# A change to a kernel

A Trainium2 kernel in Tile. Each change is traced through the code before it is run; then its result is given, and at the end why.

## The inputs

From the reference program:

~~~python
kernel_name = 'mk_gnn_preln_d1_gnn_r8_1a4c0d'
_drawn_inputs = setup_inputs
def setup_inputs(seed: int=0):
    np.random.seed(seed)
    _w = jnp.asarray
    def _rec_inputs():
        import jax
        import jax.numpy as jnp
        _gk = jax.random.key(seed)
        x = -0.0005121 + 1.001 * jax.random.normal(jax.random.fold_in(_gk, 1), (6250, 64), jnp.float32)
        _s = jax.random.randint(jax.random.fold_in(_gk, 2), (100000,), 0, 6250, jnp.int32)
        _d = jax.random.randint(jax.random.fold_in(_gk, 3), (100000,), 0, 6250, jnp.int32)
        _loop = jnp.arange(6250, dtype=jnp.int32)
        src = jnp.concatenate([_s, _d, _loop])
        dst = jnp.concatenate([_d, _s, _loop])
        _o = jnp.argsort(dst, stable=True)
        src = src[_o]
        dst = dst[_o]
        edge_attr_64 = -8.16379e-05 + 0.999858 * jax.random.normal(jax.random.fold_in(_gk, 12), (206250, 64), jnp.float32)
        return (x, src, dst, edge_attr_64)
    x, src, dst, edge_attr_64 = _rec_inputs()
    def _L0_gnn_setup():
        import jax, jax.numpy as jnp
        import numpy as np
        N_NODES = 6250
        N_EDGES = 200000
        HID = 64
        key = jax.random.key(seed)
        ks = jax.random.split(key, 8)
        node_feat = jax.random.normal(ks[0], (N_NODES, HID), dtype=jnp.float32)
        edge_feat = jax.random.normal(ks[1], (N_EDGES, HID), dtype=jnp.float32)
        src = jax.random.randint(ks[2], (N_EDGES,), 0, N_NODES, dtype=jnp.int32)
        dst = jax.random.randint(ks[3], (N_EDGES,), 0, N_NODES, dtype=jnp.int32)
        s1 = 1.0 / np.sqrt(HID)
        s2 = 1.0 / np.sqrt(2 * HID)
        W1 = jax.random.uniform(ks[4], (HID, 2 * HID), jnp.float32, -s1, s1)
        b1 = jax.random.uniform(ks[5], (2 * HID,), jnp.float32, -s1, s1)
        W2 = jax.random.uniform(ks[6], (2 * HID, HID), jnp.float32, -s2, s2)
        b2 = jax.random.uniform(ks[7], (HID,), jnp.float32, -s2, s2)
        return {'node_feat': node_feat, 'edge_feat': edge_feat, 'src': src, 'dst': dst, 'W1': W1, 'b1': b1, 'W2': W2, 'b2': b2}
    _L0_gnn_all = _L0_gnn_setup()
    _L0_gnn_in = {k: v for k, v in _L0_gnn_all.items() if k in ('W1', 'b1', 'W2', 'b2')}
    del _L0_gnn_all
    return {'x': x, 'src': src, 'dst': dst, 'edge_attr_64': edge_attr_64, 'L0_gnn_W1': _L0_gnn_in['W1'], 'L0_gnn_b1': _L0_gnn_in['b1'], 'L0_gnn_W2': _L0_gnn_in['W2'], 'L0_gnn_b2': _L0_gnn_in['b2']}
def setup_inputs(seed=0):
    import zlib
    import numpy as np
    out = dict(_drawn_inputs(seed))
    spreads = {}
    factors = {'L0_gnn_b1': 7.07, 'L0_gnn_b2': 3.761}
    for name, (base, spread) in spreads.items():
        noise = np.random.default_rng([zlib.crc32(name.encode()), seed]).standard_normal(out[name].shape)
        drawn = base * np.exp(spread * noise) if base else spread * noise
        out[name] = jnp.asarray(drawn.astype(out[name].dtype))
    for name, factor in factors.items():
        out[name] = (out[name] * factor).astype(out[name].dtype)
    return out
~~~

## The kernel

This version passes the check below. Parts that the changes do not touch are left out, as marked.

~~~python
import struct
from contextlib import ExitStack
import concourse.bass as bass
import concourse.tile as tile
from concourse import mybir
from concourse.bass import ds
from concourse.masks import make_identity
from concourse._compat import with_exitstack
F32 = mybir.dt.float32
BF16 = mybir.dt.bfloat16
I32 = mybir.dt.int32
I16 = mybir.dt.int16
U8 = mybir.dt.uint8
F8 = mybir.dt.float8e5
F32R = mybir.dt.float32r
AF = mybir.ActivationFunctionType
OP = mybir.AluOpType
AX = mybir.AxisListType
PSUM = bass.MemoryType.PSUM
P = 128
N = 6250
E = 206250
D = 64
HID = 128
EPS = 1e-5
NP = 126
J = 8
G = -(-E // (P * J))
GN = 256
GB = 2
W = 42
CN = 42
JQ = 4
JP = 3
CT = JQ * JP
CE = CT * P
CQ = JP * P
QS = (0, 9, 20, 24)
WQ = 18
QP = 32
assert WQ <= QP and JQ * QP == 128 and QS[-1] + WQ == CN
WR = 64
WR_BITS = 6
ACOLS = N + W + WR
GP = 20
GA = G - GP
EA = GA * P * J
JL = 4
assert (E - (G - 1) * P * J) <= P * JL and J % JL == 0
HI = 49
LO_BITS = 7
DST_BITS = 13
V = 3
SLOTS = 127
NX = 14
BT = 84
BN = V * BT
NW = 23
SB = 3
ST = 6
STEPS = BT // ST
FRESH = 8
SC = ST * V
TURNS = (13, 8, 3)
TURN = ((0, "k"), (1, "0"), (2, "1"), (2, "v"), (3, "p"))
SPLITS = (10, 15, 17)
CLEARS = (61, 47, 33, 19, 18)
# ... lines 68 to 83 stand in the diff
WPC = 64
TILES = (NW - 1) * BT + BTL
NWIN = TILES - NX
NS = NWIN * V
IC = -(-NWIN // P)
PC = -(-IC // 2)
FAR = 16383
NC = NS // CN
CV = CN // V
assert NC * CN == NS and BN % CN == 0 and CV * V == CN and NX == CV
RC = P // JQ
NT = -(-NC // RC)
L1 = 256
NR = GN * P * J // L1 // P
Q1 = 64
QA = Q1 + P
assert Q1 % 32 == 0 and Q1 + 96 <= GA < QA
DUMP = N + 2
A8 = 8
WS = 4
WL = 2
WE = 4
MARK = 0x4300
DIGIT_BITS = 0x4200
ONE = 0x3c
TOP = 0x60
HOTS = 3
ROWS = 3
EB = 36
HT = 18
R = 7 * EB
assert EB % HT == 0 and HT % ST == 0 and 32 * WS == P and 32 * WL >= HI and STEPS % 2 == 0 and FRESH % 2 == 0
HEAD_US = 1.7
STEP_US = 1.04
GATHER_US = 2.0
WORDS_US = 1.7
LAND_US = 4.0
NEED_P = N - 31 * GP - 6
OPENING_US = 8.0
def four_bytes(byte):
    return struct.unpack("<f", bytes([byte] * 4))[0]
@with_exitstack
def gnn_kernel(ctx: ExitStack, tc: tile.TileContext, x, src_t, dst_t, dst_g, edge, w1, b1, w2, b2, out):
    nc = tc.nc
    start = [b * BN - (NX * V if b > SB else 0) for b in range(NW)] + [NS]
    while start[-1] < N:
        start.append(min(start[-1] + BN, N))
    NB = len(start) - 1
    pairs = [(start[b + 1] - start[b]) // 2 for b in range(NB)]
    assert max(pairs) == NP and 2 * sum(pairs) == N
    def nodes(b):
        return start[b + 1] - start[b]
    def columns_of_block(b):
        return BN if b < NW - 1 else BTL * V
    def block_of(n):
        b = min(n // STEPS, NW - 1)
        return b, n - b * STEPS
    consts = ctx.enter_context(tc.tile_pool(name="consts", bufs=1))
    dram = ctx.enter_context(tc.tile_pool(name="dram", bufs=1, space=bass.MemoryType.DRAM))
    ps = ctx.enter_context(tc.tile_pool(name="ps", bufs=2, space=PSUM))
    work = ctx.enter_context(tc.tile_pool(name="work", bufs=2))
    small = ctx.enter_context(tc.tile_pool(name="small", bufs=1))
    table = dram.tile([HI * P, D], F32, name="table")
    packed = dram.tile([QA * P * J, 1], I32, name="packed")
    packed_1 = dram.tile([(Q1 + 1) * P * J, 1], I32, name="packed_1")
    agg = consts.tile([P, ACOLS], F32, name="sums")
    h2 = consts.tile([P, HI, 2 * D], F32R, name="h2")
    kq = consts.tile([P, 2, R, 2, 2], BF16, name="kq")
    kv = consts.tile([P, R, 2, 2], BF16, name="kv")
    hotb = consts.tile([P, HOTS, HT, (WS + WL) * A8], I32, name="hotb")
    late = ctx.enter_context(tc.tile_pool(name="late", bufs=1))
    pools = [tc.tile_pool(name=n, bufs=1, reuse_waits="tile") for n in ("lists", "other")]
    pr = pools[0].__enter__()
    order = tc.manual_schedule()
    order.__enter__()
    firsts_i = small.tile([P, NR], I32, name="firsts_i")
    nc.sync.dma_start(firsts_i.unsqueeze(2), dst_g.rearrange("q h (r k) -> q (h r) k", k=L1)[:, :, 0:1])
    src = pr.tile([P, GA * J], I32, name="src")
    dstn = pr.tile([P, 2, P * J], I32, name="dstn")
    dst_rows = dst_g.rearrange("q h k -> (q h) k")
# ... lines 164 to 179 left out
    starts = small.tile([1, NT * RC], F32, name="starts")
# ... lines 181 to 213 left out
    for k, of in enumerate((1.0 - W, 0.5, WQ - 0.5)):
        nc.gpsimd.memset(edge_w[:, k:k + 1], of)
    needed = small.tile([1, GP], F32, name="needed")
    nc.gpsimd.iota(needed, pattern=[[31, GP]], base=NEED_P, channel_multiplier=0,
                   allow_small_or_imprecise_dtypes=True)
# ... lines 219 to 275 left out
    pf = ps.tile([P, IC], F32, tag="po", name="pf", bufs=1)
# ... lines 277 to 302 left out
        at = rows_at + i * L1 if i < 11 else squares_at + (i - 11) * L1
# ... lines 304 to 314 left out
    rel = consts.tile([P, NT * RC, JQ, JP], BF16, name="rel")
# ... lines 316 to 320 left out
    cols = small.tile([P, NT + 1], F32, name="cols")
    cols_i = small.tile([P, NT], I32, name="cols_i")
# ... lines 323 to 330 left out
    def chunk_rows(c0, c1):
        px = known.pop(("s", c0))
# ... lines 333 to 342 left out
    def chunk_columns(t0, t1, tag="po", bufs=1):
        px = ps.tile([P, NT + 1], F32, tag=tag, name="pcols", bufs=bufs)
        quarters = known.pop(("q", t0))
        rows = [(t, quarters[:, (t - t0) * RC:(t - t0 + 1) * RC, :]) for t in range(t0, t1)]
        if t0 == 0:
            rows.append((NT, row_n))
        for t, of in rows:
            nc.tensor.matmul(px[:, t:t + 1], of.rearrange("o c q -> o (c q)"), ones[0:1, 0:1], start=True, stop=True)
        known["t", t0] = px
    def chunk_index(t0, t1):
        px = known.pop(("t", t0))
        nc.vector.tensor_copy(cols_i[:, t0:t1], px[:, t0:t1])
        nc.vector.tensor_scalar(cols[:, t0:t1], px[:, t0:t1], -float(CN), float(CN * EA), op0=OP.mult, op1=OP.add)
        if t0 == 0:
            nc.vector.tensor_copy(cols[:, NT:], px[:, NT:])
# ... lines 358 to 362 left out
    def chunk_nodes(t):
        dst = dsts.pop(t)
        relq = dst.bitcast(F32)
        nc.vector.tensor_scalar(relq, dst, cols[:, NT:], float(CN * RC * t), op0=OP.subtract, op1=OP.subtract)
        nc.vector.scalar_tensor_tensor(relq, iota_q, cols[:, t:t + 1], relq, op0=OP.subtract, op1=OP.max)
        known["n", t] = relq
    def chunk_turn(t):
        relq = known.pop(("n", t)).rearrange("r (p k) -> r k p", k=JP)
        pt = ps.tile([P, JP, P], F32, tag="po", name="pdst", bufs=1)
# ... lines 372 to 378 left out
    for b in range(NW):
# ... lines 380 to 383 left out
    of_block = [[u for u, unit in enumerate(units) if unit[0] == b] for b in range(NW)]
# ... lines 385 to 395 left out
            feats[u][k] = work.tile([P, CT, D], F32, name="feat", bufs=FEATS)
# ... lines 397 to 410 left out
    def chunk_sum(u, c):
        _, _, n, i = units[u]
        at = (i * GB + c) * D
        for k in range(JP):
            for q in range(JQ):
                j = q * JP + k
                nc.tensor.matmul(bank[q * QP:q * QP + WQ, at:at + D], hot_of[u][:, c, j, :], feats[u][c][:, j, :],
                                 start=(k == 0), stop=(k == JP - 1))
        for k in range(c, c + 1 if c < n - 1 else GB):
            load_chunk(u + FEATS // GB, k)
    def take_sums(b):
        n = sum(units[u][2] for u in of_block[b]) * D
# ... lines 423 to 434 left out
    def chunk_place(u):
# ... lines 436 to 446 left out
    def add_sums():
        for g, pa in to_add:
            done_at[g] = max(made)
            to = agg[:, ds(bases.pop(g), W)]
# ... lines 451 to 458 left out
    def sum_group(g, tiles):
        b = g % GB
        pa = bank[:, 512 - GB * W:].rearrange("p (b w) -> p b w", b=GB)[:, b, :]
        hot = hot_g.pop(g)
# ... lines 463 to 468 left out
        to_add.append((g, sum_p))
# ... lines 470 to 489 left out
    def norm_var(k):
        h0, h1 = thirds[k]
        nc.vector.tensor_reduce(var[:, h0:h1], squares.pop(k), AX.X, OP.add)
# ... lines 493 to 508 left out
        at = squares_at + 4 * L1 + h0 * D
# ... lines 510 to 513 left out
    def split_lower(k):
        h0, h1 = thirds[k]
        nc.vector.tensor_tensor(h2[:, h0:h1, D:], xh[:, h0:h1], uppers.pop(k), op=OP.subtract)
# ... lines 517 to 560 left out
        part, of = slice(e * P * JL // J, (e + 1) * P * JL // J), slice((G - 1) * J + e * JL, (G - 1) * J + (e + 1) * JL)
# ... lines 562 to 579 left out
    def unpack(i0, n, p, base, checked):
        words = words_of.pop(i0)[:p, :n]
# ... lines 582 to 620 left out
    def turn_values(i, p):
        code = unpacked.pop(i)
        pw = ps.tile([P, 512], F32, tag="po", name="pw", bufs=1)[:, :2 * P].rearrange("s (i k) -> s i k", k=2)
# ... lines 624 to 632 left out
    def key_copies(i, q, cols):
        pk = turned["k", i] if q == 0 else turned.pop(("k", i))
        for a, n, at in in_ring(cols):
# ... lines 636 to 639 left out
    def value_powers(i, cols):
        pw = turned.pop(("v", i))
        for a, n, at in in_ring(cols):
# ... lines 643 to 667 left out
        pn = ps.tile([P, IC], F32, tag="po", name="pnext", bufs=1)
# ... lines 669 to 671 left out
    def second_flags():
        ends, pn = flags["ends"], flags.pop("next")
# ... lines 674 to 678 left out
        prk = ps.tile([P, IC], F32, tag="po", name="prk", bufs=1)
# ... lines 680 to 684 left out
    def second_picks():
        flag, ends, prk = flags["flag"], flags["ends"], flags.pop("rank")
        fl = small.tile([P, 4, IC], F32, name="fl")
        rank = fl[:, 0, :]
        of = fl[:, 1:4, :].rearrange("p a i -> p i a")
# ... lines 690 to 698 left out
        pick, of = flags["pick"], flags["of"]
        px = ps.tile([P, 3], F32, tag="po", name="pxn", bufs=1)
# ... lines 701 to 703 left out
    def second_found():
        px = flags.pop("found")
# ... lines 706 to 711 left out
    def second_turn():
        pn = ps.tile([P, NX], F32, tag="po", name="psecond", bufs=1)
        nc.tensor.matmul(pn[:1, :], flags.pop("nodes"), ident[:NX, :NX], start=True, stop=True)
        flags["turned"] = pn
    def second_nodes():
        nc.vector.tensor_scalar(second_n, flags.pop("turned")[:1, :], float(DUMP), float(DUMP), op0=OP.add, op1=OP.min)
    def second_fetch():
        queue.insert(0, (WORDS_US / 2, lambda: fetch_words(2 * PC, 1, NX, [flags.pop("i")[:, :]])))
# ... lines 720 to 724 left out
        over = ps.tile([P, 512], F32, tag="po", name="over", bufs=1)[:, :GP * J]
# ... lines 726 to 731 left out
        over = ps.tile([P, 512], F32, tag="po", name="over", bufs=1)[:, :m]
# ... lines 733 to 740 left out
        pb = ps.tile([P, 3], F32, tag="po", name="pb", bufs=1)
# ... lines 742 to 744 left out
    def limits_found():
        pb = known.pop("b")
# ... lines 747 to 758 left out
        at = work.tile([P, EB, 2, A8], BF16, name="at", bufs=1)
        of = work.tile([P, EB, 2, WE], BF16, name="of", bufs=1)
# ... lines 761 to 773 left out
        at, of = codes[j * HT // EB]
# ... lines 775 to 782 left out
    def count(n):
# ... lines 784 to 791 left out
        of = pc.bitcast(U8).rearrange("p (m h k) -> p h m k", h=WPC, k=4)
        for u, v, c in ring_runs(b, s * SC, s * SC + m * V):
            to = ring[:, :, c:c + v - u].rearrange("p h (m k) -> p h m k", k=V)
            u, v = u // V - s * ST, v // V - s * ST
            ends = (0, FIRST, own) if b < NW - 1 and s == STEPS - 2 else (0, own)
            for h, z in zip(ends, ends[1:]):
# ... lines 798 to 806 left out
    after = consts.tile([P, HI * D], F32, tag="x", name="after")
    XB = 4
    spare = {}
    at = [0]
# ... lines 811 to 814 left out
    kept = [(b, min(b + XB, NW), b // XB % 2) for b in range(0, NW, XB)] + [(NW, NB, 2)]
    xs = [cut(n * 2 * D)[:NP].rearrange("p (b k d) -> p b k d", b=n, k=2) for n in (XB, XB, NB - NW)]
# ... lines 817 to 821 left out
    hids.append(spare["by_node"][:, :BN])
    hots_p = [cut(J * W) for _ in range(GB)]
    hids.append(hots_p[0][:, :BN])
    spare["hotp"] = [a.rearrange("p (j w) -> p j w", j=J) for a in hots_p]
    SECONDS = [(SB + 1) * STEPS + FRESH + 1 + 4 * k for k in range(-(-NX // 2))]
    def add_products(b):
        pv = pvs.pop(b)
# ... lines 829 to 847 left out
        b0, b1, slot = kept[g]
        assert all(b in stored for k in range(g) if kept[k][2] == slot for b in range(*kept[k][:2]))
# ... lines 850 to 860 left out
        b0, b1, slot = kept[g]
# ... lines 862 to 868 left out
    def mlp_hidden(b, k=0):
        n = start[b + 1] - start[b]
        made[b >= NW] = start[b + 1]
# ... lines 872 to 877 left out
        po = ps.tile([P, 2, D], F32, tag="pc" if k else "po", name="po", bufs=2 if k else 1)
# ... lines 879 to 881 left out
    def mlp_add(b):
        assert b in biased
        y = xs_of[b][:pairs[b]]
        nc.vector.tensor_tensor(y, outs.pop(b)[:pairs[b]], y, op=OP.add)
# ... lines 886 to 898 left out
    def fetch_h(g):
        if g not in parts_of:
            load_h(g)
        for j in range(tiles_of(g)):
            queue.append((GATHER_US, lambda j=j: gather(
                parts_of[g][:, j, :], table[:, :], src_p[:, (g - GA) * J + j:(g - GA) * J + j + 1], OP.add)))
        queue.append((0.0, lambda: fetched.setdefault(g, pool[0])))
    fetched = {}
    def pool_until(us):
        while queue and pool[0] <= us:
            cost, f = queue.pop(0)
            pool[0] += cost
            f()
    def features_h(g):
        read_bases(g, 1)
        sum_group(g, parts_of.pop(g))
        if g + ROWS < G:
            fetch_h(g + ROWS)
    fetch_pair(0)
    for i in range(4, 11):
        fetch_row(i)
    seek(2, 2)
    norm_var(0)
    for i in range(11, IC):
        fetch_row(i)
    src_turn(1)
    norm_var(1)
    firstp = small.tile([1, GP], F32, name="firstp")
    nc.vector.tensor_copy(firstp, firstp_i[:, GA % 2:])
    pe = ps.tile([P, GP], F32, tag="po", name="pe", bufs=1)
    nc.tensor.matmul(pe, ones[0:1, :], firstp, start=True, stop=True)
    seek(4, 2)
    set_by_scalar(fixed[:, :, :WS * A8], four_bytes(ONE))
    seek(6, 1)
    nc.scalar.activation(row2, pe, AF.Copy)
    src_copy(1)
    for f in unpack_pair(0):
        f()
    turn(0, P, columns(0))
    place(2, 5)
    chunk_starts(0, 2 * RC, "pc", 2)
    norm_mean(2)
    norm_center(2)
    src_merge(1)
    everything = packed.rearrange("(q k) o -> q (k o)", k=P * J)
    nc.sync.dma_start(everything[Q1:], dstn[:, 1])
    nc.sync.dma_start(everything[:Q1], dstn[:Q1, 0])
    for g in range(GA, GA + 2):
        load_h(g)
    encode(0)
    rows_of_tiles(0)
    pools[0].__exit__(None, None, None)
    ring = ctx.enter_context(pools[1]).tile([P, HI, (STEPS + FRESH) * SC], F32R, name="ring")
    norm_var(2)
    seek(7, 4)
    norm_root()
    chunk_rows(0, 2 * RC)
    chunk_quarters(0, 2)
    rows_of_tiles(1)
    chunk_columns(0, 2, "pc", 2)
    chunk_index(0, 2)
    fetch_dst(0)
    fetch_dst(1)
    fetch_pair(2)
    seek(11, 2)
    norm_scale()
    for k in range(3):
        norm_h(k)
    src_hi = late.tile([P, GP * J], I32, tag="part", name="src_hi")
    table_rows(src_p, src_hi)
    load(0)
    for g in range(GA + 2, GA + ROWS):
        load_h(g)
    load(1)
    load(2)
    before = {
        2: [lambda: [fetch_h(g) for g in range(GA, GA + ROWS)], lambda: seek(13, 2)],
        5: [lambda: chunk_nodes(0)],
        6: [lambda: chunk_turn(0), lambda: place(7, 8)],
        18: [find_groups],
# ... lines 979 to 986 stand in the diff
    }
    for k, n in enumerate(CLEARS):
        before.setdefault(n, []).append(lambda k=k: clear(k, len(CLEARS)))
    for n in range(2 * RP):
        before.setdefault(106 + 14 * n, []).append(lambda n=n: inside_rel(n))
    for k in range(3):
        before.setdefault(SPLITS[k], []).append(lambda k=k: split_upper(k))
        before.setdefault(SPLITS[k] + 1, []).append(lambda k=k: split_lower(k))
    for n, f in zip(SECOND, (second_ends, second_flags, second_ranks, second_picks, second_words, second_found, second_fetch, second_turn, second_nodes)):
        before.setdefault(n, []).append(f)
    def deadline(c):
        return c // EB * EB // ST - EB // ST + AHEAD - 1
    turns = {}
    tops = {}
    def encoded(n):
        return ((n - AHEAD) * ST // EB + 2) * EB
    def unpack_later(n, f):
        fs = []
        before.setdefault(n, []).append(lambda: fs.extend(f()))
        for k in range(4):
            before.setdefault(n + k, []).append(lambda k=k: fs[k]())
    def turn_later(n, i, p, cols):
        for k, f in TURN:
            (turns if f in "kv" else tops).setdefault(n + k, []).append(
                {"k": lambda: turn_keys(i, p), "v": lambda: turn_values(i, p), "0": lambda: key_copies(i, 0, cols),
                 "1": lambda: key_copies(i, 1, cols), "p": lambda: value_powers(i, cols)}[f])
    for i in range(1, IC):
        c0, c1 = columns(i)[0][2], columns(i)[-1][2] + columns(i)[-1][1] - columns(i)[-1][0]
        n = min((n for n in range(deadline(c0) + 1 - TURN[-1][0]) if n % STEPS in (TURNS if i > 2 else (4 * i - 2,)) and c1 - R <= encoded(n)),
                key=lambda n: (i > 2 and TURNS.index(n % STEPS), -n))
        if i > 1 and i % 2 == 0:
            ahead = 9 if i > 2 else 4
            before.setdefault(max(n - 16 - ahead, 3), []).append(lambda i=i: i > 2 and queue.insert(
                0, (WORDS_US * 2, lambda: fetch_pair(i))))
            unpack_later(n - ahead, lambda i=i: unpack_pair(i))
        assert n <= (NW - 1) * STEPS + 7
        turn_later(n, i, P, columns(i))
    n = 27
    assert n + TURN[-1][0] <= deadline(SX)
    unpack_later(n - 4, lambda: unpack(2 * PC, 1, NX, second_b, NX))
    turn_later(n, 2 * PC, NX, [(0, NX, SX)])
    for t in range(1, NT):
        n = 78 + 14 * t
        before.setdefault(n, []).append(lambda t=t: t > 1 and queue.insert(0, (GATHER_US, lambda: fetch_dst(t))))
        n = 49 if t == 1 else 87 + 14 * t
        before.setdefault(n, []).append(lambda t=t: chunk_nodes(t))
        before.setdefault(n + 3, []).append(lambda t=t: chunk_turn(t))
    def clock(n):
        return n * HEAD_US if n < STEPS else STEPS * HEAD_US + (n - STEPS) * STEP_US
    for g in range(len(kept)):
        n = 40 + 4 * g if g < 2 else 94 if kept[g][2] == 2 else XB * g * STEPS + 10
        before.setdefault(n, []).append(lambda g=g: residual(g))
        before.setdefault(min(n + 12, NSTEP - 1), []).append(lambda g=g: add_b2(g))
# ... lines 1040 to 1045 stand in the diff
        for k, f in zip((0, late, late + 1, late + 2), (mlp_hidden, mlp_product, mlp_add, mlp_store)):
# ... lines 1047 to 1060 stand in the diff
        def f():
            add_sums()
            for m in range(NW + 1, NB):
                if (start[m + 1] + 30) * (E / N) <= upto * P * J and m not in queued:
                    queued.add(m)
                    ready.append(m)
        at_step(n, f)
    assert len(PART) == FRESH + 1
    for n in range(NSTEP):
        b, s = block_of(n)
        for f in tops.get(n, []) + before.get(n, []):
            f()
        if n % 2:
            count(n)
        if n % (HT // ST) == 0:
# ... lines 1076 to 1081 stand in the diff
            add_products(b - 1)
            if b - 1 > SB:
                ready.append(b - 1)
        if n in SECONDS:
            k = SECONDS.index(n)
            add_seconds(2 * k)
            if 2 * k + 2 >= NX:
                ready[:0] = range(SB + 1)
        if s in LAYERS and ready:
            mlp(ready.pop(0), n, LAYERS[s])
        for f in later.pop(n, []) + turns.pop(n, []):
            f()
        if n >= 3:
            if s in (GROUPS if b < NW - 1 else LAST_GROUPS) and h_next < G and fetched.get(h_next, 1e9) + LAND_US <= clock(n + 2):
                group_hot(h_next)
                at_step(n + 2, features_h, h_next)
                h_next += 1
                add_later(n + 5)
            if n == 3:
                pool[0] = clock(n - 1) + OPENING_US
            pool_until(clock(n) + LAND_US)
    pool_until(2 * NSTEP * STEP_US)
    for n in sorted(later):
        for f in later[n]:
            f()
    add_sums()
    b = NW - 1
    take_sums(b)
    ends = [m for m in range(NW + 1, NB) if m not in queued and
            (start[m + 1] + 30) * (E / N) <= h_next * P * J] + ready
    queued.update(ends)
    ends = sorted(ends + [m for m in range(NW, NB) if m not in queued])
    queued.update(ends)
    rest = range(h_next, G)
    for g in rest[:GB]:
        group_hot(g)
    def last_group(g):
        add_sums()
        if g >= h_next + GB:
            group_hot(g)
        features_h(g)
    early = len([m for m in ends if m < NW])
    assert all(m < NW for m in ends[:early])
    placed = [(lambda: [chunk_place(u) for u in of_block[b]], 0)]
    pieces = []
    for m in ends[:early]:
        pieces += [(lambda m=m: mlp_hidden(m, 0), 4)] + placed + [
            (lambda m=m: mlp_product(m, 0), 2), (lambda m=m: [mlp_add(m), mlp_store(m)], 0)]
        placed = []
    pieces += placed + [(lambda g=g: last_group(g), 3) for g in rest] + [(add_sums, 3)]
    for k, m in enumerate(ends[early:], 1):
        pieces += [(lambda k=k, m=m: mlp_hidden(m, k % 3), 8), (lambda k=k, m=m: mlp_product(m, k % 3), 0),
                   (lambda m=m: [mlp_add(m), mlp_store(m)], 0)]
    whole, done, past = max(HI, sum(n for _, n in pieces)), 0, 0
    for f, n in pieces:
        f()
        past += n
        products(b, done, HI * past // whole)
        done = HI * past // whole
    products(b, done, HI)
    add_products(b)
    k = (len(ends) - early + 1) % 3
    mlp_hidden(b, k)
    mlp_product(b, k)
    mlp_add(b)
    mlp_store(b)
    for g in range(GA, G):
        assert done_at[g] <= 31 * (g - GA) + NEED_P, (g, done_at[g], 31 * (g - GA) + NEED_P)
    order.__exit__(None, None, None)
    odd = nc.values_load(odd_i, min_val=0, max_val=4)
    with tc.If(odd > 0):
        nc.vector.memset(agg, 0.0)
        firsts_of = hotb[:, 0].rearrange("p i w -> p (i w)")[:, :G].bitcast(F32)
        bases_of = hotb[0:1, 1].rearrange("p i w -> p (i w)")[:, :G]
        top = small.tile([P, 2, 2], F32, name="top")
        dst4 = [work.tile([P, P * J // 2], I32, tag="feat", bufs=FEATS, name="dst4") for _ in range(4)]
        for k in range(4):
            nc.sync.dma_start(dst4[k], dst_g[:, k // 2, k % 2 * (P * J // 2):(k % 2 + 1) * (P * J // 2)])
        wides = [work.tile([1, G], dt, tag="hotf", name="wides") for dt in (F32, I32)]
        for which in (OP.min, OP.max):
# ... lines 1162 to 1167 left out
            pe2 = ps.tile([P, GN], F32, tag="po", name="pe2", bufs=1)
# ... lines 1169 to 1199 left out
                pr2 = ps.tile([D, WR], F32, tag="po", name="pr2", bufs=1)
# ... lines 1201 to 1212 left out
def kernel(x, src, dst, edge_attr_64, L0_gnn_W1, L0_gnn_b1, L0_gnn_W2, L0_gnn_b2):
# ... lines 1214 to 1237 left out
    args = [nc.dram_tensor(f"in_{k}", a.shape, mybir.dt.from_np(a.dtype), kind="ExternalInput").ap()
            for k, a in arrays.items()]
    args.append(nc.dram_tensor("out_y", (N, D), F32, kind="ExternalOutput").ap())
# ... lines 1241 to 1244 left out
~~~

## The check

Each version is built for the chip and then run in the instruction-level simulator with its race detector on. The run must end, and the outputs must be finite and agree with the reference within bounds. A version can fail by a data race, a semaphore race, a deadlock, NaN or inf, wrong values, a read of memory that it has not written, or a refusal by the build. The simulator fills memory that was never written with NaN and refuses most reads of bytes that still belong to an earlier tile. Tile gives a tile its slot at its first write; tiles of one tag take their slots in the order in which the code first writes them, while other ready work may be reordered; a deadlock over slots is found when the kernel is built.

## Change 1, to the kernel above

~~~diff
--- before.py
+++ after.py
@@ -68,16 +68,17 @@
 SECOND = (7, 8, 9, 10, 11, 13, 14, 20, 22)
 FIRST = 12
 PART = (0, 0, 12, 12, 24, 24, 36, 36, HI)
-CHUNKS = ((9, 9), (11, 11), (13, 13))
+EARLY_CHUNKS = ((9, 9), (11, 11), (13, 13))
+CHUNKS = ((7, 9), (9, 11), (13, 15))
 FEATS = 6
 FIRST_CHUNKS = ((9, 9), (11, 11), (15, 15))
 LAST_CHUNKS = ((5, 5), (9, 9))
-HOT_AT = (3, 6, 10)
-TAKE = (4, 0)
-PLACE = (6, 3)
-GROUPS = (1, 3)
+HOT_AT = (3, 5, 10)
+TAKE = (4, 0, 2)
+PLACE = (6, 3, 5)
+GROUPS = (1, 7)
 LAST_GROUPS = (1, 5)
-LAYERS = {11: 2, 5: 2}
+LAYERS = {11: 2, 7: 2}
 BY_VECTOR = 24
 BTL = 56
 PAIR = 2 * ST
@@ -979,8 +980,8 @@
         87: [lambda: chunk_starts(2 * RC, NC)],
         89: [lambda: chunk_rows(2 * RC, NC)],
         90: [lambda: chunk_quarters(2, NT)],
-        93: [lambda: chunk_columns(2, NT)],
-        95: [lambda: chunk_index(2, NT)],
+        92: [lambda: chunk_columns(2, NT)],
+        93: [lambda: chunk_index(2, NT)],
         100: [lambda: outside(0), lambda: outside(1)],
         (NW - 1) * STEPS + 2: [limits],
         (NW - 1) * STEPS + 4: [limits_found],
@@ -1040,6 +1041,7 @@
     ready = []
     queued = set()
     later = {}
+    soon = {}
     def at_step(step, f, *a):
         later.setdefault(step, []).append(lambda: f(*a))
     def mlp(m, n, late):
@@ -1047,14 +1049,18 @@
             at_step(n + k, f, m)
     for b in range(NW):
         n = b * STEPS
-        for u, at_c, at_h in zip(of_block[b], FIRST_CHUNKS if b == 0 else CHUNKS if b < NW - 1 else LAST_CHUNKS, HOT_AT):
+        for u, at_c, at_h in zip(of_block[b], FIRST_CHUNKS if b == 0 else EARLY_CHUNKS if b == 1 else CHUNKS if b < NW - 1 else LAST_CHUNKS, HOT_AT):
             at_step(n + (at_c[0] - 2 if b == 0 else at_h), chunk_hot, u)
             for c in range(units[u][2]):
-                at_step(n + at_c[c], chunk_sum, u, c)
+                k = at_c[c]
+                when = later
+                if 1 < b < NW - 1:
+                    when = soon if k in (7, STEPS + 1) else turns if (k, c) == (9, 0) else later
+                when.setdefault(n + k, []).append(lambda u=u, c=c: chunk_sum(u, c))
         if b < NW - 1:
-            at_step(n + STEPS + TAKE[b > 0], take_sums, b)
+            at_step(n + STEPS + TAKE[min(b, 2)], take_sums, b)
             for u in of_block[b]:
-                at_step(n + STEPS + PLACE[b > 0], chunk_place, u)
+                at_step(n + STEPS + PLACE[min(b, 2)], chunk_place, u)
     h_next = GA
     def add_later(n):
         upto = h_next
@@ -1076,6 +1082,8 @@
             rows_of_tiles(n // (HT // ST) + 1)
         if n % (EB // ST) == AHEAD and n // (EB // ST) * EB + EB < TILES:
             encode(n // (EB // ST) + 1)
+        for f in soon.pop(n, []):
+            f()
         if b and 1 <= s < FRESH:
             products(b - 1, PART[s], PART[s + 1])
         if b and s == FRESH:
~~~

### Trace

1. The diff, hunk by hunk.
 - `CHUNKS` splits each unit's two chunk sums over two steps; the old value is kept as `EARLY_CHUNKS`. `HOT_AT`, `TAKE`, `PLACE`, `GROUPS` and `LAYERS` move. Touched: PSUM `bank`, the `hot_of` and `feat` tiles, `agg`, PSUM tag `po`.
 - `chunk_columns(2, NT)` and `chunk_index(2, NT)` move from 93/95 to 92/93: tag `po`, `cols`, `cols_i`.
 - `soon = {}` is new.
 - The block loop spreads `chunk_sum` over `soon`, `turns` and `later`; `TAKE` and `PLACE` are indexed by `min(b, 2)`.
 - The step loop runs `soon` just before `products`.

2. Constants. `STEPS` = 84 // 6 = 14. A full block has 252 // 42 = 6 chunks, so three units of two; the last has 168 // 42 = 4, so two units. `NS` = 5670 and `NC` = 135, so one block has 5 chunks (22·6 + 4 = 136, less one). `TAKE` and `PLACE` have three entries and index at most 2. `soon` and `turns` exist before the loop, and lambdas bind `u` and `c` as defaults.

3. Order of the sums for b = 2 (n = 28). u0c0 is at 35 in `soon`. At 37, u0c1 is in `later` and u1c0 in `turns`. Then u1c1 at 39, u2c0 at 41, u2c1 at 43 in `soon`. Does step 37 keep u0c1 first? `later.pop(n, []) + turns.pop(n, [])` puts it first. Each sum calls `load_chunk(u + FEATS // GB, k)` for its own c, so the `feat` allocation order stays u0c0, u0c1, u1c0 and so on. The one-chunk unit has `c < n - 1` false and loads both k, as written. The six `feat` slots are each asked for after the matmuls of the sum just issued.

4. Is `bank` taken complete and before overwrite? u2c1 of block b runs at step 1 of block b+1, `take_sums` at step 2, and the next u0c0 at step 7. For b = 21, u2c1 is at 309, the take at 310 and the last block's first sum at 313. Block 1 keeps take 0 with sums ended at 13; block 0 keeps 4 after its sum at 15. Columns `(i * GB + c) * D` end at 384, below 428 where `pa` begins. That closes.

5. Accumulation flags. Group features move to step 9 (7 + 2), the step of u0c1 and u1c0. Could one start clear another open group's bits? The Trainium skill's PSUM page says a first matmul clears bits over the bank and written quadrants, and leaves data. Each `chunk_sum` runs start to stop within one call, its four q in separate quadrants. `sum_group` is also one call; its matmuls are left out. Finished data survives cleared bits. Splitting c over steps falls between complete groups, not inside one.

6. Hot tiles. Unit 1's hot moves from 6 to 5, unit 0's last use stays 9, and unit 2's hot is at 10. Unit 1 ends at 11, unit 2 at 15, and the next unit 0 hot is at 17. At most two are live. In the last block step 5 lists u0's two sums before u1's `chunk_hot`, by append order. Is `rel` ready for the earlier hot? Chunk 32 is in block 5, unit 1, hot at 75; `chunk_turn(1)` is at 52. Chunk 64 is in block 10, unit 2, hot at 150; turn at 118.

7. Tag `po` has one buffer, and `manual_schedule` keeps code order, so a tile begun while an older one still has a later reader is the deadlock risk. `mlp_product` writes `po` at layer + 2 and `mlp_add` reads it at + 3. For layer 7 that is `later` 9 to `later` 10. `turn_values` runs in `turns` at steps 1, 5 or 10, read by `value_powers` in `tops` at 2, 6 or 11. At step 10 `mlp_add` is in `later`, ahead of `turns`. `inside_rel` is at step 8, outside 9 to 10. `chunk_turn` is at step 6.

8. Around 92: ready fills with blocks 0..3 at 89, where no layer remains, so block 0 starts at 91, with its product at 93 and add at 94. `chunk_columns` writes at `before` 92 and `chunk_index` reads at `before` 93, ahead of `later` 93. With the old 93/95 the product would have come between them; the move removes that. A `turn_values` in `turns` 94 would follow `mlp_add`. `chunk_quarters` at 90 precedes 92, and the first new `cols` use, `chunk_nodes(2)`, is at 115. The `limits` tile lives from step 2 to 4 of the last block; an add from layer 11 ends at step 0.

9. Layer order and build assertions. Starts: block 0 at 91, 1 at 95, 2 at 105, 3 at 109, 5 at 119, 6 at 123, 7 at 133, 8 at 137. `residual(2)` at 122 needs blocks 0..3 stored: block 3 is stored at 113. `residual(3)` at 178 needs 4..7: 7 is stored at 137. `add_b2(2)` at 134 precedes block 8's add at 140. `chunk_place` at step 5 still precedes `add_products` at 8 and `ready`.

10. Does moving groups to (1, 7) starve the tail? After the loop `pool_until` runs once, so a gather queued afterwards would never issue; group 201 must be queued by `features_h(198)` inside the loop. Gathers cost 16 µs a group. Group 198, the 17th, is fetched near 11.4 + 272 + about 27 = 310 µs; adding 4 allows n of about 291, so slot 295 serves it, features at 297. Later slots 301 and 309 remain, and three groups of lookahead cover the longest gap of 8 steps. Group 201 is queued in time.

11. The tail. Group 199 may go at 309, features 311, add at 314; then `ready` gets m = 24 since (6174 + 30)·33 = 204732 ≤ 200·1024. Layer 7 at 315 then starts it, with product 317. Its add at 318 and store at 319 are past the ten last steps, but `for n in sorted(later)` runs them before anything else takes `po`. Is `done_at` still met? For g = 200, 6174 ≤ 5624 + 31·18 = 6182; g = 201 is looser. Block 25 (6250) comes after all groups.

12. Group adds: `add_later` gives steps 6 and 12, after features at 3 and 9. The `g % GB` region is reused only two groups later. The bodies of `take_sums`, `chunk_place` and `mlp_hidden` are partly left out; at step 5 no printed `po` tile is open when the place runs.

13. Weighing: no fault was met. The riskiest access is the single `po` slot at 92 to 94 and at 9 to 10, closed by `later.pop(n, []) + turns.pop(n, [])` and the 92/93 move. Remaining doubt is in omitted slot counts. The forecast is a pass.

Verdict before the run: it passes the check (chance of passing: 83 in 100).

### Result

The version passed the check. It also gave the right result on a Trainium2 chip.

## Why change 1 passed

A near version deadlocked:

~~~text
DeadlockException: Deadlock detected!
Tile po_2815 (needed by I-2816, InstMatmult from kernel.py::881) is waiting for a slot of tag 'po' (without tag= or offset=, a tile's tag is its name) of pool 'ps' (bufs=1); all of that tag's slots are held by pcols_2781.
Tile feat_2835 (needed by I-2836, InstDMACopy from kernel.py::398) is waiting for a slot of tag 'feat' (without tag= or offset=, a tile's tag is its name) of pool 'work' (bufs=6); all of that tag's slots are held by feat_2456, feat_2503, feat_2543, feat_2580, feat_2753, feat_2813.
If the tiles on a line above must be live at the same time, raise bufs= for their tag or give some of them another tag.
[cut]
~~~

From that version to this one:

~~~diff
--- before.py
+++ after.py
@@ -981,6 +981,6 @@
         89: [lambda: chunk_rows(2 * RC, NC)],
         90: [lambda: chunk_quarters(2, NT)],
-        93: [lambda: chunk_columns(2, NT)],
-        95: [lambda: chunk_index(2, NT)],
+        92: [lambda: chunk_columns(2, NT)],
+        93: [lambda: chunk_index(2, NT)],
         100: [lambda: outside(0), lambda: outside(1)],
         (NW - 1) * STEPS + 2: [limits],
~~~

The tight place is tag `po` in pool `ps`, one slot under `bufs=1`. `LAYERS = {11: 2, 7: 2}` moves the layer of block 0 from step 89 to 91: `ready[:0] = range(SB + 1)` runs at 65 + 4·6 = 89, and 91 = 6·14 + 7. With `late` 2, `mlp_product` writes `po` at 93 and `mlp_add` reads it at 94.

In this version `92: [lambda: chunk_columns(2, NT)]` begins `pcols`, and `93: [lambda: chunk_index(2, NT)]` reads it through `known.pop(("t", t0))`. `before` runs ahead of `later` inside a step, so that last reader precedes the product.

In the near version columns ran at 93 and index at 95. The product of step 93 stood between them and waited for a slot that only a later reader frees, while `tc.manual_schedule()` fixes the order. The message names exactly that: `po_2815`, needed by an `InstMatmult`, waits while `pcols_2781` holds the slot. The `feat_2835` wait is likely a consequence, its slots being freed by matmuls behind the stuck one; the message is cut.

The earlier 93/95 was protected by layer step 5: product at 91, add at 92. The rule: where `tc.manual_schedule()` fixes the order, a later tile of a one-slot tag may not come before the last reader of the earlier one if that reader stands behind work that waits for the later tile, as `chunk_index` at 95 stood behind `mlp_add` at 94. No program came of the near version, so it reached no chip.

The trace in hindsight. The forecast was right. Step 8 decided it: it put block 0's layer at 91, its product at 93, and saw that 93/95 would place the product between columns and index.

Step 7 is false twice. "`chunk_turn` is at step 6" fails for t = 1: 49 + 3 = 52 = 42 + 10, step 10. "at steps 1, 5 or 10" omits `turn_values` for i = 1 and i = 2, at steps 4 and 8. Neither meets an `mlp_product` tile: block 4 is first in `ready`, at 78.

Steps 5 and 12 rested partly on left-out bodies. The pass settles their doubts, and those about slot counts, for this build.

To carry over. When layer steps move in a manually ordered kernel, list every writer and last reader of each one-slot PSUM tag by step and by list within the step, and check that no other tile of the tag begins between them.
